# A change to a kernel

A Trainium2 kernel in Tile. Each change is traced through the code before it is run; then its result is given, and at the end why.

## The inputs

From the reference program:

~~~python
kernel_name = 'mk_adaln_ffn_d1_seqx_r2_f89b1b'
~~~

The reference program's inputs, by name, type and shape:

~~~text
x: float32 [8, 1024, 512]
cond_512: float32 [8, 256]
L0_cond_weight: float32 [512, 512]
L0_cond_bias: float32 [512]
L0_cond_affine_w: float32 [512, 256]
L0_cond_affine_b: float32 [512]
L0_ffn_router_w: float32 [64, 512]
L0_ffn_e_bias: float32 [64]
L0_ffn_gate_w: float32 [64, 512, 256]
L0_ffn_up_w: float32 [64, 512, 256]
L0_ffn_down_w: float32 [64, 256, 512]
L0_ffn_sh_gate_w: float32 [512, 1024]
L0_ffn_sh_up_w: float32 [512, 1024]
L0_ffn_sh_down_w: float32 [1024, 512]
~~~

## The kernel

This version passes the check below. Parts that the changes do not touch are left out, as marked.

~~~python
from collections import defaultdict, deque
from contextlib import ExitStack
import concourse.bass as bass
import concourse.tile as tile
from concourse import mybir
from concourse._compat import with_exitstack
from concourse.masks import make_identity
F32 = mybir.dt.float32
F32R = mybir.dt.float32r
BF16 = mybir.dt.bfloat16
I32 = mybir.dt.int32
AF = mybir.ActivationFunctionType
ALU = mybir.AluOpType
AX = mybir.AxisListType
SYNC = mybir.DependencyInfo(mybir.DependencyClass.Sync, mybir.DependencyReason.DATA)
P = 128
C = 512
NB8 = 8
TOK = 8192
NG = 16
E = 64
H = 256
HS = 1024
CAP = TOK
SLOTS = 6
T_ALL = 576
T_STATIC = 529
BLOCK = 8
AHEAD = 5
UNITS = (2.3, 2.3, 3.0, 3.6, 3.6, 3.4, 3.6, 3.6, 1.0)
@with_exitstack
def kernel_body(
    ctx: ExitStack,
    tc: tile.TileContext,
    x: bass.AP,
    cond_w: bass.AP,
    weight: bass.AP,
    bias: bass.AP,
    affine_w: bass.AP,
    affine_b: bass.AP,
    router_w: bass.AP,
    e_bias: bass.AP,
    gate_w: bass.AP,
    up_w: bass.AP,
    down_w: bass.AP,
    sh_gate_w: bass.AP,
    sh_up_w: bass.AP,
    sh_down_w: bass.AP,
    out: bass.AP,
):
    nc = tc.nc
    xf = x.rearrange("b l c -> (b l) c")
    EN = mybir.EngineType
    ordered = ExitStack()
    ordered.enter_context(tc.manual_schedule(engines={EN.PE, EN.Activation, EN.DVE, EN.SP}))
    dram = ctx.enter_context(tc.tile_pool(name="dram", bufs=1, space=bass.MemoryType.DRAM))
    wd = dram.tile([E, P, 6144], F32, name="wd")
    yd = dram.tile([TOK + P, C], F32, name="yd")
    tab = dram.tile([E * CAP + P, 2], I32, name="tab")
    const = ctx.enter_context(tc.tile_pool(name="const", bufs=1))
    psum = ctx.enter_context(tc.tile_pool(name="psum", bufs=1, space=bass.MemoryType.PSUM))
    def ps_gu(name):
        return psum.tile([P, 512], F32, tag="gu", bufs=2, name=name)
    def ps_dn(name):
        return psum.tile([P, 512], F32, tag="dn", bufs=4, name=name)
    def ps_tr(name):
        return psum.tile([P, 512], F32, tag="tr", bufs=1, name=name)
    def ps_rt(name):
        return psum.tile([P, 512], F32, tag="rt", bufs=1, name=name)
    idf = const.tile([P, P], F32, name="idf")
    make_identity(nc, idf)
    ones_bf = const.tile([P, P], BF16, name="ones_bf")
    nc.gpsimd.memset(ones_bf, 1.0)
    tri_bf = const.tile([P, P], BF16, name="tri_bf")
    nc.gpsimd.affine_select(
        tri_bf, ones_bf, pattern=[[1, P]], compare_op=ALU.is_gt, fill=0.0, base=0, channel_multiplier=-1
    )
    jmask = const.tile([P, 8, 8], F32, name="jmask")
    nc.gpsimd.memset(jmask, 0.0)
    for j in range(1, 8):
        nc.gpsimd.memset(jmask[:, j, 0:j], 1.0)
    base = const.tile([P, E], F32, name="base")
    base0 = const.tile([P, E], F32, name="base0")
    warm = const.tile([P, 1], F32, name="warm")
    ebias = const.tile([P, E], F32, name="ebias")
    tokid = const.tile([P, 4, 8], I32, name="tokid")
    nc.gpsimd.iota(tokid, pattern=[[P, 4], [0, 8]], base=0, channel_multiplier=1)
    low = const.tile([E, E], F32, name="low")
    onesf = const.tile([E, E], F32, name="onesf")
# ... lines 90 to 93 left out
    eid64 = const.tile([E, 1], F32, name="eid64")
    nc.gpsimd.iota(eid64, pattern=[[0, 1]], base=-64 * 64, channel_multiplier=64, allow_small_or_imprecise_dtypes=True)
    met = const.tile([P, T_ALL], I32, name="met")
    ntot = const.tile([1, 1], I32, name="ntot")
    mmul = const.tile([P, 1], F32, name="mmul")
    nc.vector.memset(mmul, 1.0)
    nc.vector.memset(mmul[0:1], float(P))
    madd = const.tile([P, 1], F32, name="madd")
    nc.vector.memset(madd, 0.0)
    nc.vector.memset(madd[0:1], float(E * CAP))
    rpool = ctx.enter_context(tc.tile_pool(name="rpool", bufs=1))
    apool = ctx.enter_context(tc.tile_pool(name="apool", bufs=1))
    wpool = ctx.enter_context(tc.tile_pool(name="wpool", bufs=1))
    wsl = wpool.tile([P, SLOTS, 6144], F32R, name="wsl")
    rest = wpool.tile([P, 4, 512], F32, name="rest")
# ... lines 109 to 113 left out
    def sh_fetch(j):
        fetched[j] = raws[0:3]
        for w_, rg in ((sh_gate_w, fetched[j][0]), (sh_up_w, fetched[j][1])):
            nc.sync.dma_start(
                rg.rearrange("p (c f) -> p c f", c=4), w_[:, j * P : j * P + P].rearrange("(c p) f -> p c f", p=P)
            )
        nc.sync.dma_start(fetched[j][2], sh_down_w[j * P : j * P + P, :])
    def sh_split(j):
        o = j % 2 * 3072
        gu = wsl[:, 2 + j // 2, o : o + 2048].rearrange("p (k b f) -> p k b f", k=2, b=2)
        dn = wsl[:, 2 + j // 2, o + 2048 : o + 3072].rearrange("p (b f) -> p b f", b=2)
        for raw, hi, lo in zip(fetched.pop(j), (gu[:, 0, 0], gu[:, 1, 0], dn[:, 0]), (gu[:, 0, 1], gu[:, 1, 1], dn[:, 1])):
            nc.scalar.copy(hi, raw)
            nc.vector.tensor_tensor(lo, raw, hi.bitcast(F32), ALU.subtract)
        shw[j] = (gu, dn)
    wth = wsl[:, 0, 4096:6144].rearrange("p (c f) -> p c f", c=4)
    wtl = wsl[:, 1, 0:2048].rearrange("p (c f) -> p c f", c=4)
    st = apool.tile([P, 4, NB8], F32, name="st")
    dt_ = apool.tile([P, 4, NB8], F32, name="dt_")
    bia = apool.tile([P, 4], F32, name="bia")
    rwt = apool.tile([P, 4, E], F32, name="rwt")
    xr = {}
    def x_load(g, t0=0, t1=4):
        xr.setdefault(g, [])
        for t in range(t0, t1):
            v = apool.tile([P, C], F32, tag="xy", bufs=4, name=f"xr_{g}_{t}")
            r = g * 512 + t * P
            nc.sync.dma_start(v, xf[r : r + P, :])
            xr[g].append(v)
    aw = []
    for q in range(2):
        a_ = apool.tile([P, 2, 256], F32, tag="xb", bufs=2, name=f"aw_{q}")
        nc.sync.dma_start(a_, affine_w[q * 256 : q * 256 + 256, :].rearrange("(q p) d -> p q d", p=P))
        aw.append(a_)
    cw = apool.tile([NB8, 256], F32, tag="sg", name="cw")
    nc.sync.dma_start(cw, cond_w)
    ab = apool.tile([P, 4], F32, name="ab")
    nc.sync.dma_start(ab, affine_b.rearrange("(q p) -> p q", p=P))
    wr = []
    for q in range(4):
        a_ = apool.tile([P, C], F32, tag="yh", bufs=4, name=f"wr_{q}")
        nc.sync.dma_start(a_, weight[q * P : q * P + P, :])
        wr.append(a_)
    x_load(0)
    nc.sync.dma_start(bia, bias.rearrange("(q p) -> p q", p=P))
    rw = apool.tile([E, C], F32, tag="hh", bufs=2, name="rw")
    nc.sync.dma_start(rw, router_w)
    nc.sync.dma_start(ebias, e_bias.rearrange("(o e) -> o e", o=1).to_broadcast((P, E)))
    awt = [apool.tile([P, C], F32, tag="yr", bufs=2, name=f"awt_{d}") for d in range(2)]
    setup = apool.tile([P, C], F32, tag="hl", bufs=2, name="setup")
    tmp_n = [0]
    def tmp(n, dt=F32):
        o = tmp_n[0]
        tmp_n[0] += n
        return setup[:, o : o + n].bitcast(dt)
    cwt = tmp(2 * NB8).rearrange("p (d b) -> p d b", d=2)
    for d in range(2):
        pt = ps_gu(f"pawt_{d}")
        for q in range(4):
            nc.tensor.transpose(pt[:, q * P : q * P + P], aw[q // 2][:, q % 2, d * P : d * P + P], idf)
        nc.scalar.copy(awt[d], pt)
        pc = ps_rt(f"pcwt_{d}")
        nc.tensor.transpose(pc[:, :NB8], cw[:, d * P : d * P + P], idf[:NB8, :NB8])
        nc.vector.tensor_copy(cwt[:, d, :], pc[:, :NB8])
    s2 = tmp(4 * NB8).rearrange("p (q b) -> p q b", q=4)
    wt2 = [apool.tile([P, C], F32, tag="yl", bufs=4, name=f"wt2_{cc}") for cc in range(4)]
    pwt = []
    for cc in range(4):
        if cc == 2:
            pst = ps_rt("pst")
            for q in range(4):
                for d in range(2):
                    nc.tensor.matmul(
                        pst[:, q * NB8 : q * NB8 + NB8],
                        awt[d][:, q * P : q * P + P],
                        cwt[:, d, :],
                        start=d == 0,
                        stop=d == 1,
                    )
            for q in range(4):
                nc.vector.tensor_scalar(
                    st[:, q, :], pst[:, q * NB8 : q * NB8 + NB8], 1.0 / 16.0, ab[:, q : q + 1], ALU.mult, ALU.add
                )
            nc.vector.tensor_tensor(s2, st, st, ALU.mult)
        pt = ps_dn(f"pwt_{cc}")
        for q in range(4):
            nc.tensor.transpose(pt[:, q * P : q * P + P], wr[q][:, cc * P : cc * P + P], idf)
        nc.scalar.copy(wth[:, cc, :], pt)
        nc.vector.tensor_tensor(wtl[:, cc, :], pt, wth[:, cc, :].bitcast(F32), ALU.subtract)
        pwt.append(pt)
    xh = [None] * 4
    xl = [None] * 4
    def xt(g, cc, bank):
        b = g // 2
        pt = bank(f"xt_{g}_{cc}")
        for t in range(4):
            nc.tensor.transpose(pt[:, t * P : t * P + P], xr[g][t][:, cc * P : cc * P + P], idf)
        h_ = wsl[:, 0, cc * 512 : cc * 512 + 512]
        l_ = wsl[:, 0, 2048 + cc * 512 : 2560 + cc * 512]
        s = st[:, cc, b : b + 1]
        nc.scalar.activation(h_, pt, AF.Copy, scale=s)
        nc.vector.scalar_tensor_tensor(l_, pt, s, h_.bitcast(F32), ALU.mult, ALU.subtract)
        xh[cc], xl[cc] = h_, l_
    for cc, bank in enumerate((ps_gu, ps_gu, ps_tr, ps_rt)):
        xt(0, cc, bank)
    for cc in range(4):
        nc.scalar.activation(wt2[cc], pwt[cc], AF.Square)
    def demodulation():
        pd = ps_dn("pd")
        for q in range(4):
            for cc in range(4):
                nc.tensor.matmul(
                    pd[:, q * NB8 : q * NB8 + NB8], wt2[cc][:, q * P : q * P + P], s2[:, cc, :], start=cc == 0, stop=cc == 3
                )
        dv = tmp(32)
        nc.vector.tensor_scalar(dv, pd[:, :32], 1e-8, None, ALU.add)
        dq = tmp(32)
        nc.scalar.activation(dq, dv, AF.Sqrt)
        nc.scalar.activation(warm, idf[:, 0:1], AF.Silu)
        d0 = tmp(32)
        nc.vector.reciprocal(d0, dq)
        d1 = tmp(32)
        nc.vector.tensor_tensor(d1, d0, d0, ALU.mult)
        nc.vector.tensor_tensor(d1, d1, dv, ALU.mult)
        nc.vector.tensor_scalar(d1, d1, -0.5, 1.5, ALU.mult, ALU.add)
        nc.vector.tensor_tensor(dt_.rearrange("p q b -> p (q b)"), d0, d1, ALU.mult)
        pr = ps_dn("pr")
        for cc in range(4):
            nc.tensor.transpose(pr[:, cc * E : cc * E + E], rw[:, cc * P : cc * P + P], idf[:E, :E])
        nc.vector.tensor_copy(rwt.rearrange("p c e -> p (c e)"), pr[:, : 4 * E])
    unit_raw = {}
    def unit_load(u):
        e, k = divmod(u, 6)
        raw = raws[u % 4]
        if k < 4:
            nc.sync.dma_start(raw[:, 0:H], gate_w[e, k * P : k * P + P, :])
            nc.sync.dma_start(raw[:, H : 2 * H], up_w[e, k * P : k * P + P, :])
        else:
            nc.sync.dma_start(raw, down_w[e, (k - 4) * P : (k - 4) * P + P, :])
        unit_raw[u] = raw
    def unit_split(u):
        raw = unit_raw.pop(u)
        sp_ = splits[u % 4]
        nc.scalar.copy(sp_[:, 0, :], raw)
        nc.vector.tensor_tensor(sp_[:, 1, :], raw, sp_[:, 0, :].bitcast(F32), ALU.subtract)
        return sp_
    n_units = 6 * E
    ustate = {"load": 0, "split": 0, "store": None, "acc": 0.0}
    def unit_step():
        if ustate["split"] >= n_units and ustate["store"] is None:
            return
        if ustate["store"] is not None:
            u, sp_ = ustate["store"]
            e, k = divmod(u, 6)
            nc.sync.dma_start(wd[e, :, k * 1024 : k * 1024 + 1024], sp_.rearrange("p b f -> p (b f)").bitcast(F32))
            ustate["store"] = None
        if ustate["split"] < ustate["load"]:
            u = ustate["split"]
            ustate["store"] = (u, unit_split(u))
            ustate["split"] += 1
        while ustate["load"] < min(n_units, ustate["split"] + 4):
            unit_load(ustate["load"])
            ustate["load"] += 1
    routing = deque()
    rate = [0.0]
    def advance():
        if routing:
            try:
                return next(routing[0])
            except StopIteration:
                routing.popleft()
        return False
    speed = [1]
    def fill(n=1, units=0.0):
        for _ in range(n * speed[0]):
            if advance():
                break
        ustate["acc"] += rate[0] * units
        while ustate["acc"] >= 1.0:
            ustate["acc"] -= 1.0
            unit_step()
    scatters = []
    def route(g, lg):
        sc = rpool.tile([P, 256], F32, tag="sc", name=f"sc_{g}")
        nc.scalar.activation(sc, lg[:, :256], AF.Sigmoid)
        nc.scalar.activation(warm, idf[:, 0:1], AF.Silu)
        sb = rpool.tile([P, 256], F32, tag="r1", name=f"sb_{g}")
# ... lines 301 to 308 left out
        h1 = rpool.tile([P, 32, 4], F32, tag="r2", name=f"h1_{g}")
        l1 = rpool.tile([P, 32, 4], F32, tag="r3", name=f"l1_{g}")
        nc.vector.tensor_tensor(h1, v[:, :, 0:4], v[:, :, 4:8], ALU.max)
        nc.vector.tensor_tensor(l1, v[:, :, 0:4], v[:, :, 4:8], ALU.min)
        h2 = rpool.tile([P, 32, 2], F32, tag="h2", name=f"h2_{g}")
        m2 = rpool.tile([P, 32, 2], F32, tag="m2", name=f"m2_{g}")
        l2 = rpool.tile([P, 32, 2], F32, tag="l2", name=f"l2_{g}")
# ... lines 316 to 320 left out
        h3 = rpool.tile([P, 32, 1], F32, tag="h3", name=f"h3_{g}")
        m3 = rpool.tile([P, 32, 1], F32, tag="m3", name=f"m3_{g}")
        l3 = rpool.tile([P, 32, 1], F32, tag="l3", name=f"l3_{g}")
# ... lines 324 to 327 left out
        gs = rpool.tile([P, 4, 8], F32, tag="gs", name=f"gs_{g}")
# ... lines 329 to 332 left out
        gt = rpool.tile([P, 4, 8, 8], F32, tag="r2", name=f"gt_{g}")
        ge = rpool.tile([P, 4, 8, 8], F32, tag="r3", name=f"ge_{g}")
# ... lines 335 to 347 left out
        cnt = rpool.tile([P, 32], F32, tag="cnt", name=f"cnt_{g}")
        nc.vector.tensor_reduce(cnt, gt.rearrange("p t j i -> p (t j) i"), AX.X, ALU.add)
        pen = rpool.tile([P, 32], F32, tag="pen", name=f"pen_{g}")
        nc.vector.tensor_scalar(pen, cnt, 3.5, -1.0e30, ALU.is_gt, ALU.mult)
        msk = rpool.tile([P, 256], F32, tag="r3", name=f"msk_{g}")
# ... lines 353 to 356 left out
        mx = rpool.tile([P, 32], F32, tag="mx", name=f"mx_{g}")
        mr = rpool.tile([P, 256], F32, tag="r2", name=f"mr_{g}")
# ... lines 359 to 366 left out
        sel = rpool.tile([P, 256], BF16, tag="sel", name=f"sel_{g}")
# ... lines 368 to 382 left out
        pos = rpool.tile([P, 256], F32, tag="r1", name=f"pos_{g}")
# ... lines 384 to 392 left out
        p8 = rpool.tile([P, 32], F32, tag="p8", name=f"p8_{g}")
        posi = rpool.tile([P, 32], I32, tag="posi", bufs=2, name=f"posi_{g}")
        vals = rpool.tile([P, 32, 2], I32, tag="vals", bufs=2, name=f"vals_{g}")
        nc.vector.tensor_scalar(vals[:, :, 0], tokid.rearrange("p a k -> p (a k)"), float(g * 512), None, ALU.add)
        jk = rpool.tile([P, 256], F32, tag="r2", name=f"jk_{g}")
        w8 = rpool.tile([P, 32], F32, tag="w8", name=f"w8_{g}")
        den = rpool.tile([P, 4], F32, tag="den", name=f"den_{g}")
        def place(t0, t1):
            d_ = den[:, t0:t1]
            w_ = w8[:, t0 * 8 : t1 * 8].rearrange("p (t k) -> p t k", k=8)
# ... lines 403 to 440 left out
    def front(m):
        tc.add_to_no_dep_group("front", m.ins)
        last_mm[0] = m.ins
    def cond_products(g, oc):
        p_ = (ps_tr, ps_rt, ps_gu, ps_gu)[oc](f"cond_{g}_{oc}")
        n = 0
        for a_, b_ in ((wth, xh), (wtl, xh), (wth, xl)):
            for cc in range(4):
                front(nc.tensor.matmul(p_, a_[:, cc, oc * P : oc * P + P], b_[cc], start=n == 0, stop=n == 11))
                n += 1
        free[0] = free[1] = last_mm[0]
        return p_
    def cond(g):
# ... lines 454 to 459 left out
        for oc in range(4):
            p_ = ps[oc] if g == 0 else cond_products(g, oc)
            yt = apool.tile([P, 512], F32, tag="xy", bufs=4, name=f"yt_{g}_{oc}")
            nc.scalar.activation(yt, p_, AF.Identity, bias=bia[:, oc : oc + 1], scale=dt_[:, oc, b : b + 1])
            nc.vector.tensor_scalar(yt, yt, 256.0, -256.0, ALU.min, ALU.max)
            yh = apool.tile([P, 512], F32R, tag="yh", bufs=4, name=f"yh_{g}_{oc}")
            yl = apool.tile([P, 512], F32R, tag="yl", bufs=4, name=f"yl_{g}_{oc}")
            nc.scalar.copy(yh, yt)
            nc.vector.tensor_tensor(yl, yt, yh.bitcast(F32), ALU.subtract)
            yts.append(yt)
            yhs.append(yh)
            yls.append(yl)
            if oc < 2:
                fill(0, UNITS[8])
        return yts, yhs, yls
    def rows(g, t, yts, lg):
        pt = ps_tr(f"yr_{g}_{t}")
        for oc in range(4):
            nc.tensor.transpose(pt[:, oc * P : oc * P + P], yts[oc][:, t * P : t * P + P], idf)
        for oc in range(4):
            nc.tensor.matmul(
                lg[:, t * E : t * E + E], yts[oc][:, t * P : t * P + P], rwt[:, oc, :], start=oc == 0, stop=oc == 3
            )
        yr = apool.tile([P, 512], F32, tag="yr", bufs=2, name=f"yr_{g}_{t}")
        nc.scalar.copy(yr, pt)
        r = g * 512 + t * P
        nc.sync.dma_start(yd[r : r + P, :], yr)
    def gu_half(g, j, half, yh, yl):
        gu = shw[j][0]
        p_ = ps_gu(f"gu_{g}_{j}_{half}")
        for n in range(12):
            cc, k = divmod(n, 3) if j == 0 and half == 0 else (n % 4, n // 4)
            b_, m_ = ((0, yh), (1, yh), (0, yl))[k]
            front(nc.tensor.matmul(p_, gu[:, half, b_, cc * P : cc * P + P], m_[cc], start=n == 0, stop=n == 11))
        return p_
    def gate(g, j, pg):
        sg = apool.tile([P, 512], F32, tag="sg", name=f"sg_{g}_{j}")
        nc.scalar.activation(sg, pg, AF.Silu)
        return sg
    def hidden(g, j, sg, pu):
        nc.vector.tensor_tensor(sg, sg, pu, ALU.mult)
        hh = apool.tile([P, 512], F32R, tag="hh", bufs=2, name=f"hh_{g}_{j}")
        hl = apool.tile([P, 512], F32R, tag="hl", bufs=2, name=f"hl_{g}_{j}")
        nc.scalar.copy(hh, sg)
        nc.vector.tensor_tensor(hl, sg, hh.bitcast(F32), ALU.subtract)
        return hh, hl
    def sh_down(j, pd_, hh, hl):
        dn = shw[j][1]
        for t in range(4):
            for n, (a_, b_) in enumerate(((hh, 0), (hh, 1), (hl, 0))):
                front(
                    nc.tensor.matmul(
                        pd_[t], a_[:, t * P : t * P + P], dn[:, b_, :], start=j == 0 and n == 0, stop=j == 7 and n == 2
                    )
                )
        free[2 + j // 2] = last_mm[0]
    xbs = {}
    def xb_load(g, t):
        r = g * 512 + t * P
        if t < 2:
            xb = apool.tile([P, 512], F32, tag="yr", bufs=2, name=f"xb_{g}_{t}")
        else:
            xb = apool.tile([P, 512], F32, tag="xb", bufs=2, name=f"xb_{g}_{t}")
        nc.sync.dma_start(xb, xf[r : r + P, :])
        xbs[g, t] = xb
    def shared_out(g, pd_):
        for t in range(4):
            r = g * 512 + t * P
            xb = xbs.pop((g, t))
            nc.vector.tensor_tensor(xb, pd_[t], xb, ALU.add)
            nc.sync.dma_start(out[r : r + P, :], xb)
    def tables():
        padrow = scratch[:, 0 : 2 * P].bitcast(I32).rearrange("p (j s) -> p j s", s=2)
# ... lines 533 to 535 left out
        nc.vector.memset(zeros, 0.0)
        zrow = zeros.unsqueeze(1).to_broadcast((P, C // P, P))
        nc.gpsimd.iota(padid, pattern=[[1, P]], base=TOK, channel_multiplier=0)
        nc.vector.tensor_copy(padrow[:, :, 0], padid)
        nc.sync.dma_start(yd[TOK : TOK + P, :].rearrange("p (a c) -> p a c", c=P), zrow)
        nc.sync.dma_start(out[TOK : TOK + P, :].rearrange("p (a c) -> p a c", c=P), zrow)
        nc.sync.dma_start(
            tab[E * CAP :, :].rearrange("(o j) s -> o (j s)", o=1), padrow[0:1].rearrange("p j s -> p (j s)")
        )
        return padrow
    def pad_table(padrow, a0, a1):
        nc.sync.dma_start(
            tab[0 : E * CAP, :].rearrange("(p a j) s -> p a (j s)", p=P, j=P)[:, a0:a1],
            padrow.rearrange("p j s -> p (j s)").unsqueeze(1).to_broadcast((P, a1 - a0, 2 * P)),
        )
    def plan():
        used = [0]
        def mt(n):
            o = used[0]
            used[0] += n
            return wsl[0:E, 0, o : o + n]
        sq = rpool.tile([P, 4, E], F32, tag="r3", name="plan_sq")
        sc_ = rpool.tile([P, 16], F32, name="plan_sc")
        col = iter(range(16))
        def one(dt=F32, rows=E):
            k = next(col)
            return sc_[0:rows, k : k + 1].bitcast(dt)
        irow = mt(T_ALL)
        nc.gpsimd.iota(irow, pattern=[[1, T_ALL]], base=0, channel_multiplier=0, allow_small_or_imprecise_dtypes=True)
        irow = irow.bitcast(F32)
        c_a, c_b, c_i, c_f = (mt(P) for _ in range(4))
# ... lines 567 to 586 left out
        pc = ps_tr("pntc")
# ... lines 588 to 596 left out
        c1 = sq[0:E, 1]
# ... lines 598 to 638 left out
        for a0, a1, bank in ((0, 512, ps_tr), (512, T_ALL, ps_rt)):
# ... lines 640 to 645 left out
    def routed(t0, t1, tag, relax):
        s_ = defaultdict(dict)
        done = {}
        def wload(i):
            e = nc.sync.value_load(met[32:33, i : i + 1], min_val=0, max_val=E - 1)
            s = nc.sync.value_load(met[64:65, i : i + 1], min_val=0, max_val=SLOTS - 1)
            f = nc.sync.value_load(met[96:97, i : i + 1], min_val=0, max_val=1)
            d = nc.sync.dma_start(
                wsl[:, bass.ds(s, 1), :].bitcast(F32), wd[bass.ds(e, 1)].rearrange("o p f -> p o f"), cond=f
            )
            s_[i]["w"] = d.ins
            if relax:
                prior = done[i - SLOTS] if i - SLOTS >= t0 else free[i]
                tc.add_manual_dep(d.ins, prior.name, SYNC, reason="slot is free")
                keep = [prior]
                tc.declare_no_dep(d.ins, group="front", keep=keep, reason="another slot")
                if done:
                    tc.declare_no_dep(d.ins, group=tag + "m", keep=keep, reason="another slot")
                if i > t0:
                    tc.declare_no_dep(d.ins, group=tag + "w", reason="another slot")
                tc.add_to_no_dep_group(tag + "w", d.ins)
        def gather(i):
            off = nc.sync.value_load(met[0:1, i : i + 1], min_val=0, max_val=E * CAP)
            ix = rpool.tile([P, 2], I32, tag="ix", bufs=8, name=f"ix_{i}")
            d = nc.sync.dma_start(ix, tab[bass.ds(off, P), :])
            if first_idx[0]:
                first_idx[0] = False
                for sc_ in scatters:
                    tc.add_manual_dep(d.ins, sc_.name, SYNC, reason="positions are written")
            xg = apool.tile([P, C], F32, tag="xy" if i % 8 < 4 else "yl", bufs=4, name=f"xg_{i}")
            nc.gpsimd.indirect_dma_start(xg, None, yd[:, :], bass.IndirectOffsetOnAxis(ap=ix[:, 0:1], axis=0))
            s_[i]["ix"], s_[i]["xg"] = ix, xg
        def turn(i):
            xg = s_[i]["xg"]
            pt = ps_tr(f"pt_{i}")
            for c in range(4):
                nc.tensor.transpose(pt[:, c * P : c * P + P], xg[:, c * P : c * P + P], idf)
            h_ = apool.tile([P, 512], F32R, tag="hh", bufs=2, name=f"gxh_{i}")
            l_ = apool.tile([P, 512], F32R, tag="hl", bufs=2, name=f"gxl_{i}")
            nc.scalar.copy(h_, pt)
            nc.vector.tensor_tensor(l_, pt, h_.bitcast(F32), ALU.subtract)
            s_[i]["x"] = (h_, l_)
        def slot_of(i):
            s_[i]["sl"] = nc.tensor.value_load(met[64:65, i : i + 1], min_val=0, max_val=SLOTS - 1)
        def up(i):
            h_, l_ = s_[i]["x"]
            if i == t0:
                slot_of(i)
            sl = s_[i]["sl"]
            mms = s_[i]["mm"] = []
            p_ = ps_gu(f"pg_{i}")
            n = 0
            for a_, b_ in ((h_, 0), (h_, 1), (l_, 0)):
                for c in range(4):
                    o = c * 1024 + b_ * 512
                    mms.append(
                        nc.tensor.matmul(
                            p_,
                            a_[:, c * P : c * P + P],
                            wsl[:, bass.ds(sl, 1), o : o + 512].rearrange("p o f -> p (o f)"),
                            start=n == 0,
                            stop=n == 11,
                        ).ins
                    )
                    n += 1
                    if n == 6 and i + 1 < t1:
                        slot_of(i + 1)
            sg = apool.tile([P, H], F32, tag="yr", bufs=2, name=f"gsg_{i}")
            nc.scalar.activation(sg, p_[:, 0:H], AF.Silu)
            hf = apool.tile([P, H], F32, tag="sg", name=f"ghf_{i}")
            nc.vector.tensor_tensor(hf, sg, p_[:, H : 2 * H], ALU.mult)
            s_[i]["h"] = hf
        def turn_h(i):
            hf = s_[i]["h"]
            pt = ps_rt(f"ph_{i}")
            for c in range(2):
                nc.tensor.transpose(pt[:, c * P : c * P + P], hf[:, c * P : c * P + P], idf)
            h_ = apool.tile([P, H], F32R, tag="yh", bufs=4, name=f"ghh_{i}")
            l_ = apool.tile([P, H], F32R, tag="yh", bufs=4, name=f"ghl_{i}")
            nc.scalar.copy(h_, pt[:, :H])
            nc.vector.tensor_tensor(l_, pt[:, :H], h_.bitcast(F32), ALU.subtract)
            s_[i]["hs"] = (h_, l_)
        def down(i):
            h_, l_ = s_[i]["hs"]
            sl = s_[i]["sl"]
            mms = s_[i]["mm"]
            p_ = ps_dn(f"po_{i}")
            n = 0
            for a_, b_ in ((h_, 0), (h_, 1), (l_, 0)):
                for c in range(2):
                    o = 4096 + c * 1024 + b_ * 512
                    mms.append(
                        nc.tensor.matmul(
                            p_,
                            a_[:, c * P : c * P + P],
                            wsl[:, bass.ds(sl, 1), o : o + 512].rearrange("p o f -> p (o f)"),
                            start=n == 0,
                            stop=n == 5,
                        ).ins
                    )
                    n += 1
            if relax:
                for q, m in enumerate(mms):
                    tc.add_to_no_dep_group(tag + "m", m)
                    if q == 0:
                        tc.add_manual_dep(m, s_[i]["w"].name, SYNC, reason="weights")
                    tc.declare_no_dep(m, group=tag + "w", keep=[s_[i]["w"]] if q == 0 else [], reason="another slot")
                done[i] = mms[-1]
            ix = s_[i]["ix"]
            o_ = rest[:, i % 4]
            nc.scalar.activation(o_, p_, AF.Copy, scale=ix[:, 1:2].bitcast(F32))
            nc.gpsimd.indirect_dma_start(
                out[:, :], bass.IndirectOffsetOnAxis(ap=ix[:, 0:1], axis=0), o_, None, compute_op=ALU.add
            )
        for i in range(t0, min(t0 + SLOTS - 2, t1)):
            wload(i)
        for i in range(t0, min(t0 + AHEAD, t1)):
            gather(i)
        turn(t0)
        yield
        for i in range(t0, t1 + 1):
            if i + AHEAD < t1:
                gather(i + AHEAD)
            if i + SLOTS - 2 < t1:
                wload(i + SLOTS - 2)
            if i < t1:
                up(i)
                if i + 1 < t1:
                    turn(i + 1)
            if i > t0:
                down(i - 1)
            if i < t1:
                turn_h(i)
    iot = tmp(E, I32)
    nc.gpsimd.iota(iot, pattern=[[CAP, E]], base=1, channel_multiplier=0)
    nc.vector.tensor_copy(base, iot)
    nc.vector.tensor_copy(base0, iot)
# ... lines 783 to 787 left out
    for g in range(NG):
        last = g == NG - 1
        yts, yhs, yls = ys
        lg = ps_rt(f"lg_{g}")
        pd_ = None
        hs = None
        for j in range(8):
# ... lines 795 to 813 left out
            if not last and j == 2:
                x_load(g + 1, 2, 4)
            if j > 0:
                if pd_ is None:
                    pd_ = [ps_dn(f"dn_{g}_{t}") for t in range(4)]
                sh_down(j - 1, pd_, *hs)
            hs = hidden(g, j, sg, pu)
            if g == 0 and j < 6:
                sh_split(j + 2)
            if g == 0 and j == 1:
                padrow = tables()
            if g == 0 and 1 <= j < 6:
                pad_table(padrow, (j - 1) * 7, min(j * 7, 32))
            if g >= NG - 2 and j == 0:
                speed[0] = 3 if last else 2
            if g == 0 and j == 5:
                rate[0] = 0.95
# ... lines 831 to 836 left out
                xb_load(g, j - 3)
            fill(2, UNITS[j] * 2 / 3)
            if not last and 3 <= j < 7:
                xt(g + 1, j - 3, ps_tr)
        if not last:
            while routing:
                advance()
            ys = cond(g + 1)
        else:
            while routing:
                advance()
            tiles = routed(0, T_STATIC, "r", True)
            next(tiles)
        sh_down(7, pd_, *hs)
        shared_out(g, pd_)
    ordered.close()
    ctx.enter_context(tc.manual_schedule())
    for _ in tiles:
        pass
    n_tiles = nc.values_load(ntot[0:1, 0:1], min_val=0, max_val=T_ALL)
    with ExitStack() as nest:
        for t in range(T_STATIC, T_ALL, BLOCK):
            nest.enter_context(tc.If(n_tiles > t))
            for _ in routed(t, min(t + BLOCK, T_ALL), f"b{t}", False):
                pass
_INS = [
    "x",
    "cond_512",
    "L0_cond_weight",
    "L0_cond_bias",
    "L0_cond_affine_w",
    "L0_cond_affine_b",
    "L0_ffn_router_w",
    "L0_ffn_e_bias",
    "L0_ffn_gate_w",
    "L0_ffn_up_w",
    "L0_ffn_down_w",
    "L0_ffn_sh_gate_w",
    "L0_ffn_sh_up_w",
    "L0_ffn_sh_down_w",
]
def kernel(**inputs):
    import numpy as _np
    import concourse.bacc as _bacc
    import concourse.tile as _tile
    from concourse import mybir as _mybir
    from concourse.bass_utils import run_bass_kernel_spmd as _run
    nc = _bacc.Bacc("TRN2", target_bir_lowering=False, num_devices=1)
    arrays, args = {}, []
    for name in _INS:
        a = _np.ascontiguousarray(inputs[name])
        arrays[f"in_{name}_dram"] = a
        args.append(nc.dram_tensor(f"in_{name}_dram", a.shape, _mybir.dt.from_np(a.dtype), kind="ExternalInput").ap())
    args.append(nc.dram_tensor("out_0_dram", (TOK + P, C), F32, kind="ExternalOutput").ap())
    with _tile.TileContext(nc) as tc:
        kernel_body(tc, *args)
    r = _run(nc, [arrays], core_ids=[0])
    return r.results[0]["out_0_dram"][:TOK].reshape(inputs["x"].shape)
~~~

## The check

Each version is built for the chip and then run in the instruction-level simulator with its race detector on. The run must end, and the outputs must be finite and agree with the reference within bounds. A version can fail by a data race, a semaphore race, a deadlock, NaN or inf, wrong values, a read of memory that it has not written, or a refusal by the build. The simulator fills memory that was never written with NaN and refuses most reads of bytes that still belong to an earlier tile. Tile gives a tile its slot at its first write; tiles of one tag take their slots in the order in which the code first writes them, while other ready work may be reordered; a deadlock over slots is found when the kernel is built.

## Change 1, to the kernel above

~~~diff
--- before.py
+++ after.py
@@ -9,6 +9,7 @@
 F32R = mybir.dt.float32r
 BF16 = mybir.dt.bfloat16
 I32 = mybir.dt.int32
+U16 = mybir.dt.uint16
 AF = mybir.ActivationFunctionType
 ALU = mybir.AluOpType
 AX = mybir.AxisListType
@@ -27,21 +28,22 @@
 T_STATIC = 529
 BLOCK = 8
 AHEAD = 5
+TURNS = 2
 UNITS = (2.3, 2.3, 3.0, 3.6, 3.6, 3.4, 3.6, 3.6, 1.0)
 @with_exitstack
 def kernel_body(
     ctx: ExitStack,
     tc: tile.TileContext,
     x: bass.AP,
-    cond_w: bass.AP,
-    weight: bass.AP,
+    x_t: bass.AP,
+    cond_t: bass.AP,
+    weight_t: bass.AP,
     bias: bass.AP,
-    affine_w: bass.AP,
+    affine_t: bass.AP,
     affine_b: bass.AP,
-    router_w: bass.AP,
+    router_t: bass.AP,
     e_bias: bass.AP,
-    gate_w: bass.AP,
-    up_w: bass.AP,
+    gate_up_w: bass.AP,
     down_w: bass.AP,
     sh_gate_w: bass.AP,
     sh_up_w: bass.AP,
@@ -49,13 +51,12 @@
     out: bass.AP,
 ):
     nc = tc.nc
-    xf = x.rearrange("b l c -> (b l) c")
     EN = mybir.EngineType
     ordered = ExitStack()
     ordered.enter_context(tc.manual_schedule(engines={EN.PE, EN.Activation, EN.DVE, EN.SP}))
     dram = ctx.enter_context(tc.tile_pool(name="dram", bufs=1, space=bass.MemoryType.DRAM))
     wd = dram.tile([E, P, 6144], F32, name="wd")
-    yd = dram.tile([TOK + P, C], F32, name="yd")
+    yd = dram.tile([TOK + P, 2, C], U16, name="yd")
     tab = dram.tile([E * CAP + P, 2], I32, name="tab")
     const = ctx.enter_context(tc.tile_pool(name="const", bufs=1))
     psum = ctx.enter_context(tc.tile_pool(name="psum", bufs=1, space=bass.MemoryType.PSUM))
@@ -133,33 +134,12 @@
     bia = apool.tile([P, 4], F32, name="bia")
     rwt = apool.tile([P, 4, E], F32, name="rwt")
     xr = {}
-    def x_load(g, t0=0, t1=4):
+    def x_load(g, c0=0, c1=4):
         xr.setdefault(g, [])
-        for t in range(t0, t1):
-            v = apool.tile([P, C], F32, tag="xy", bufs=4, name=f"xr_{g}_{t}")
-            r = g * 512 + t * P
-            nc.sync.dma_start(v, xf[r : r + P, :])
+        for cc in range(c0, c1):
+            v = apool.tile([P, 512], F32, tag="xy", bufs=4, name=f"xr_{g}_{cc}")
+            nc.sync.dma_start(v, x_t[cc * P : cc * P + P, g * 512 : g * 512 + 512])
             xr[g].append(v)
-    aw = []
-    for q in range(2):
-        a_ = apool.tile([P, 2, 256], F32, tag="xb", bufs=2, name=f"aw_{q}")
-        nc.sync.dma_start(a_, affine_w[q * 256 : q * 256 + 256, :].rearrange("(q p) d -> p q d", p=P))
-        aw.append(a_)
-    cw = apool.tile([NB8, 256], F32, tag="sg", name="cw")
-    nc.sync.dma_start(cw, cond_w)
-    ab = apool.tile([P, 4], F32, name="ab")
-    nc.sync.dma_start(ab, affine_b.rearrange("(q p) -> p q", p=P))
-    wr = []
-    for q in range(4):
-        a_ = apool.tile([P, C], F32, tag="yh", bufs=4, name=f"wr_{q}")
-        nc.sync.dma_start(a_, weight[q * P : q * P + P, :])
-        wr.append(a_)
-    x_load(0)
-    nc.sync.dma_start(bia, bias.rearrange("(q p) -> p q", p=P))
-    rw = apool.tile([E, C], F32, tag="hh", bufs=2, name="rw")
-    nc.sync.dma_start(rw, router_w)
-    nc.sync.dma_start(ebias, e_bias.rearrange("(o e) -> o e", o=1).to_broadcast((P, E)))
-    awt = [apool.tile([P, C], F32, tag="yr", bufs=2, name=f"awt_{d}") for d in range(2)]
     setup = apool.tile([P, C], F32, tag="hl", bufs=2, name="setup")
     tmp_n = [0]
     def tmp(n, dt=F32):
@@ -167,57 +147,54 @@
         tmp_n[0] += n
         return setup[:, o : o + n].bitcast(dt)
     cwt = tmp(2 * NB8).rearrange("p (d b) -> p d b", d=2)
+    nc.sync.dma_start(cwt, cond_t.rearrange("(d p) b -> p d b", p=P))
+    awt = []
     for d in range(2):
-        pt = ps_gu(f"pawt_{d}")
-        for q in range(4):
-            nc.tensor.transpose(pt[:, q * P : q * P + P], aw[q // 2][:, q % 2, d * P : d * P + P], idf)
-        nc.scalar.copy(awt[d], pt)
-        pc = ps_rt(f"pcwt_{d}")
-        nc.tensor.transpose(pc[:, :NB8], cw[:, d * P : d * P + P], idf[:NB8, :NB8])
-        nc.vector.tensor_copy(cwt[:, d, :], pc[:, :NB8])
+        a_ = apool.tile([P, C], F32, tag="yr", bufs=2, name=f"awt_{d}")
+        nc.sync.dma_start(a_, affine_t[d * P : d * P + P, :])
+        awt.append(a_)
+    ab = apool.tile([P, 4], F32, name="ab")
+    nc.sync.dma_start(ab, affine_b.rearrange("(q p) -> p q", p=P))
+    wr = []
+    for cc in range(4):
+        a_ = apool.tile([P, C], F32, tag="yh", bufs=4, name=f"wr_{cc}")
+        nc.sync.dma_start(a_, weight_t[cc * P : cc * P + P, :])
+        wr.append(a_)
+    x_load(0)
+    nc.sync.dma_start(bia, bias.rearrange("(q p) -> p q", p=P))
+    nc.sync.dma_start(rwt, router_t.rearrange("(c p) e -> p c e", p=P))
+    nc.sync.dma_start(ebias, e_bias.rearrange("(o e) -> o e", o=1).to_broadcast((P, E)))
+    pst = ps_rt("pst")
+    for q in range(4):
+        for d in range(2):
+            nc.tensor.matmul(
+                pst[:, q * NB8 : q * NB8 + NB8], awt[d][:, q * P : q * P + P], cwt[:, d, :], start=d == 0, stop=d == 1
+            )
+    for q in range(4):
+        nc.vector.tensor_scalar(
+            st[:, q, :], pst[:, q * NB8 : q * NB8 + NB8], 1.0 / 16.0, ab[:, q : q + 1], ALU.mult, ALU.add
+        )
     s2 = tmp(4 * NB8).rearrange("p (q b) -> p q b", q=4)
     wt2 = [apool.tile([P, C], F32, tag="yl", bufs=4, name=f"wt2_{cc}") for cc in range(4)]
-    pwt = []
+    nc.vector.tensor_tensor(s2, st, st, ALU.mult)
     for cc in range(4):
-        if cc == 2:
-            pst = ps_rt("pst")
-            for q in range(4):
-                for d in range(2):
-                    nc.tensor.matmul(
-                        pst[:, q * NB8 : q * NB8 + NB8],
-                        awt[d][:, q * P : q * P + P],
-                        cwt[:, d, :],
-                        start=d == 0,
-                        stop=d == 1,
-                    )
-            for q in range(4):
-                nc.vector.tensor_scalar(
-                    st[:, q, :], pst[:, q * NB8 : q * NB8 + NB8], 1.0 / 16.0, ab[:, q : q + 1], ALU.mult, ALU.add
-                )
-            nc.vector.tensor_tensor(s2, st, st, ALU.mult)
-        pt = ps_dn(f"pwt_{cc}")
-        for q in range(4):
-            nc.tensor.transpose(pt[:, q * P : q * P + P], wr[q][:, cc * P : cc * P + P], idf)
-        nc.scalar.copy(wth[:, cc, :], pt)
-        nc.vector.tensor_tensor(wtl[:, cc, :], pt, wth[:, cc, :].bitcast(F32), ALU.subtract)
-        pwt.append(pt)
+        nc.scalar.copy(wth[:, cc, :], wr[cc])
+        nc.vector.tensor_tensor(wtl[:, cc, :], wr[cc], wth[:, cc, :].bitcast(F32), ALU.subtract)
     xh = [None] * 4
     xl = [None] * 4
-    def xt(g, cc, bank):
+    def xt(g, cc):
         b = g // 2
-        pt = bank(f"xt_{g}_{cc}")
-        for t in range(4):
-            nc.tensor.transpose(pt[:, t * P : t * P + P], xr[g][t][:, cc * P : cc * P + P], idf)
+        v = xr[g][cc]
         h_ = wsl[:, 0, cc * 512 : cc * 512 + 512]
         l_ = wsl[:, 0, 2048 + cc * 512 : 2560 + cc * 512]
         s = st[:, cc, b : b + 1]
-        nc.scalar.activation(h_, pt, AF.Copy, scale=s)
-        nc.vector.scalar_tensor_tensor(l_, pt, s, h_.bitcast(F32), ALU.mult, ALU.subtract)
+        nc.scalar.activation(h_, v, AF.Copy, scale=s)
+        nc.vector.scalar_tensor_tensor(l_, v, s, h_.bitcast(F32), ALU.mult, ALU.subtract)
         xh[cc], xl[cc] = h_, l_
-    for cc, bank in enumerate((ps_gu, ps_gu, ps_tr, ps_rt)):
-        xt(0, cc, bank)
     for cc in range(4):
-        nc.scalar.activation(wt2[cc], pwt[cc], AF.Square)
+        xt(0, cc)
+    for cc in range(4):
+        nc.scalar.activation(wt2[cc], wr[cc], AF.Square)
     def demodulation():
         pd = ps_dn("pd")
         for q in range(4):
@@ -237,17 +214,12 @@
         nc.vector.tensor_tensor(d1, d1, dv, ALU.mult)
         nc.vector.tensor_scalar(d1, d1, -0.5, 1.5, ALU.mult, ALU.add)
         nc.vector.tensor_tensor(dt_.rearrange("p q b -> p (q b)"), d0, d1, ALU.mult)
-        pr = ps_dn("pr")
-        for cc in range(4):
-            nc.tensor.transpose(pr[:, cc * E : cc * E + E], rw[:, cc * P : cc * P + P], idf[:E, :E])
-        nc.vector.tensor_copy(rwt.rearrange("p c e -> p (c e)"), pr[:, : 4 * E])
     unit_raw = {}
     def unit_load(u):
         e, k = divmod(u, 6)
         raw = raws[u % 4]
         if k < 4:
-            nc.sync.dma_start(raw[:, 0:H], gate_w[e, k * P : k * P + P, :])
-            nc.sync.dma_start(raw[:, H : 2 * H], up_w[e, k * P : k * P + P, :])
+            nc.sync.dma_start(raw, gate_up_w[e, k * P : k * P + P, :])
         else:
             nc.sync.dma_start(raw, down_w[e, (k - 4) * P : (k - 4) * P + P, :])
         unit_raw[u] = raw
@@ -480,10 +452,12 @@
             nc.tensor.matmul(
                 lg[:, t * E : t * E + E], yts[oc][:, t * P : t * P + P], rwt[:, oc, :], start=oc == 0, stop=oc == 3
             )
-        yr = apool.tile([P, 512], F32, tag="yr", bufs=2, name=f"yr_{g}_{t}")
-        nc.scalar.copy(yr, pt)
+        yr = apool.tile([P, 2, 512], U16, tag="yr", bufs=2, name=f"yr_{g}_{t}")
+        halves = pt.bitcast(U16).rearrange("p (c h) -> p h c", h=2)
+        nc.scalar.copy(yr[:, 0], halves[:, 1])
+        nc.vector.tensor_copy(yr[:, 1], halves[:, 0])
         r = g * 512 + t * P
-        nc.sync.dma_start(yd[r : r + P, :], yr)
+        nc.sync.dma_start(yd[r : r + P], yr)
     def gu_half(g, j, half, yh, yl):
         gu = shw[j][0]
         p_ = ps_gu(f"gu_{g}_{j}_{half}")
@@ -520,7 +494,7 @@
             xb = apool.tile([P, 512], F32, tag="yr", bufs=2, name=f"xb_{g}_{t}")
         else:
             xb = apool.tile([P, 512], F32, tag="xb", bufs=2, name=f"xb_{g}_{t}")
-        nc.sync.dma_start(xb, xf[r : r + P, :])
+        nc.sync.dma_start(xb, x[r : r + P, :])
         xbs[g, t] = xb
     def shared_out(g, pd_):
         for t in range(4):
@@ -537,7 +511,9 @@
         zrow = zeros.unsqueeze(1).to_broadcast((P, C // P, P))
         nc.gpsimd.iota(padid, pattern=[[1, P]], base=TOK, channel_multiplier=0)
         nc.vector.tensor_copy(padrow[:, :, 0], padid)
-        nc.sync.dma_start(yd[TOK : TOK + P, :].rearrange("p (a c) -> p a c", c=P), zrow)
+        nc.sync.dma_start(
+            yd[TOK : TOK + P].rearrange("p h c -> p (h c)").rearrange("p (a c) -> p a c", c=2 * P), zrow.bitcast(U16)
+        )
         nc.sync.dma_start(out[TOK : TOK + P, :].rearrange("p (a c) -> p a c", c=P), zrow)
         nc.sync.dma_start(
             tab[E * CAP :, :].rearrange("(o j) s -> o (j s)", o=1), padrow[0:1].rearrange("p j s -> p (j s)")
@@ -672,18 +648,25 @@
                 first_idx[0] = False
                 for sc_ in scatters:
                     tc.add_manual_dep(d.ins, sc_.name, SYNC, reason="positions are written")
-            xg = apool.tile([P, C], F32, tag="xy" if i % 8 < 4 else "yl", bufs=4, name=f"xg_{i}")
-            nc.gpsimd.indirect_dma_start(xg, None, yd[:, :], bass.IndirectOffsetOnAxis(ap=ix[:, 0:1], axis=0))
+            xg = apool.tile([P, 2 * C], U16, tag="xy", bufs=4, name=f"xg_{i}")
+            nc.gpsimd.indirect_dma_start(
+                xg, None, yd.rearrange("r h c -> r (h c)"), bass.IndirectOffsetOnAxis(ap=ix[:, 0:1], axis=0)
+            )
             s_[i]["ix"], s_[i]["xg"] = ix, xg
         def turn(i):
-            xg = s_[i]["xg"]
-            pt = ps_tr(f"pt_{i}")
-            for c in range(4):
-                nc.tensor.transpose(pt[:, c * P : c * P + P], xg[:, c * P : c * P + P], idf)
+            xt_ = apool.tile([P, 8, P], U16, tag="yl", bufs=4, name=f"xt_{i}")
+            nc.sync.dma_start(xt_, s_[i]["xg"], transpose=True)
+            s_[i]["xt"] = xt_.rearrange("p k t -> p (k t)")
+        def words(i):
+            xt_ = s_[i]["xt"]
+            w_ = rest[:, 3]
+            halves = w_.bitcast(U16).rearrange("p (t h) -> p h t", h=2)
+            nc.vector.tensor_copy(halves[:, 1], xt_[:, 0:512])
+            nc.vector.tensor_copy(halves[:, 0], xt_[:, 512:1024])
             h_ = apool.tile([P, 512], F32R, tag="hh", bufs=2, name=f"gxh_{i}")
             l_ = apool.tile([P, 512], F32R, tag="hl", bufs=2, name=f"gxl_{i}")
-            nc.scalar.copy(h_, pt)
-            nc.vector.tensor_tensor(l_, pt, h_.bitcast(F32), ALU.subtract)
+            nc.scalar.copy(h_, w_)
+            nc.vector.tensor_tensor(l_, w_, h_.bitcast(F32), ALU.subtract)
             s_[i]["x"] = (h_, l_)
         def slot_of(i):
             s_[i]["sl"] = nc.tensor.value_load(met[64:65, i : i + 1], min_val=0, max_val=SLOTS - 1)
@@ -752,7 +735,7 @@
                     tc.declare_no_dep(m, group=tag + "w", keep=[s_[i]["w"]] if q == 0 else [], reason="another slot")
                 done[i] = mms[-1]
             ix = s_[i]["ix"]
-            o_ = rest[:, i % 4]
+            o_ = rest[:, i % 3]
             nc.scalar.activation(o_, p_, AF.Copy, scale=ix[:, 1:2].bitcast(F32))
             nc.gpsimd.indirect_dma_start(
                 out[:, :], bass.IndirectOffsetOnAxis(ap=ix[:, 0:1], axis=0), o_, None, compute_op=ALU.add
@@ -761,17 +744,21 @@
             wload(i)
         for i in range(t0, min(t0 + AHEAD, t1)):
             gather(i)
-        turn(t0)
+        for i in range(t0, min(t0 + TURNS, t1)):
+            turn(i)
+        words(t0)
         yield
         for i in range(t0, t1 + 1):
             if i + AHEAD < t1:
                 gather(i + AHEAD)
+            if i + TURNS < t1:
+                turn(i + TURNS)
             if i + SLOTS - 2 < t1:
                 wload(i + SLOTS - 2)
             if i < t1:
                 up(i)
                 if i + 1 < t1:
-                    turn(i + 1)
+                    words(i + 1)
             if i > t0:
                 down(i - 1)
             if i < t1:
@@ -837,7 +824,7 @@
                 xb_load(g, j - 3)
             fill(2, UNITS[j] * 2 / 3)
             if not last and 3 <= j < 7:
-                xt(g + 1, j - 3, ps_tr)
+                xt(g + 1, j - 3)
         if not last:
             while routing:
                 advance()
@@ -859,34 +846,39 @@
             nest.enter_context(tc.If(n_tiles > t))
             for _ in routed(t, min(t + BLOCK, T_ALL), f"b{t}", False):
                 pass
-_INS = [
-    "x",
-    "cond_512",
-    "L0_cond_weight",
-    "L0_cond_bias",
-    "L0_cond_affine_w",
-    "L0_cond_affine_b",
-    "L0_ffn_router_w",
-    "L0_ffn_e_bias",
-    "L0_ffn_gate_w",
-    "L0_ffn_up_w",
-    "L0_ffn_down_w",
-    "L0_ffn_sh_gate_w",
-    "L0_ffn_sh_up_w",
-    "L0_ffn_sh_down_w",
-]
+def layout(inputs):
+    import numpy as _np
+    v = {k: _np.asarray(a) for k, a in inputs.items()}
+    x = v["x"].reshape(TOK, C)
+    arrays = {
+        "x": x,
+        "x_t": x.T,
+        "cond_t": v["cond_512"].T,
+        "weight_t": v["L0_cond_weight"].T,
+        "bias": v["L0_cond_bias"],
+        "affine_t": v["L0_cond_affine_w"].T,
+        "affine_b": v["L0_cond_affine_b"],
+        "router_t": v["L0_ffn_router_w"].T,
+        "e_bias": v["L0_ffn_e_bias"],
+        "gate_up": _np.concatenate([v["L0_ffn_gate_w"], v["L0_ffn_up_w"]], axis=2),
+        "down": v["L0_ffn_down_w"],
+        "sh_gate": v["L0_ffn_sh_gate_w"],
+        "sh_up": v["L0_ffn_sh_up_w"],
+        "sh_down": v["L0_ffn_sh_down_w"],
+    }
+    return {f"in_{k}_dram": _np.ascontiguousarray(a) for k, a in arrays.items()}
 def kernel(**inputs):
     import numpy as _np
     import concourse.bacc as _bacc
     import concourse.tile as _tile
     from concourse import mybir as _mybir
     from concourse.bass_utils import run_bass_kernel_spmd as _run
+    arrays = layout(inputs)
     nc = _bacc.Bacc("TRN2", target_bir_lowering=False, num_devices=1)
-    arrays, args = {}, []
-    for name in _INS:
-        a = _np.ascontiguousarray(inputs[name])
-        arrays[f"in_{name}_dram"] = a
-        args.append(nc.dram_tensor(f"in_{name}_dram", a.shape, _mybir.dt.from_np(a.dtype), kind="ExternalInput").ap())
+    args = [
+        nc.dram_tensor(name, a.shape, _mybir.dt.from_np(a.dtype), kind="ExternalInput").ap()
+        for name, a in arrays.items()
+    ]
     args.append(nc.dram_tensor("out_0_dram", (TOK + P, C), F32, kind="ExternalOutput").ap())
     with _tile.TileContext(nc) as tc:
         kernel_body(tc, *args)
~~~

### Trace

1. The diff, hunk by hunk.
 - `U16` and `TURNS = 2` are added; the arguments become host-laid-out arrays.
 - `yd` becomes U16 `[TOK + P, 2, C]`, still 2048 bytes a row.
 - `x_load` loads `x_t` blocks into tag `xy`. The loads into tags `xb`, `sg` and `hh` go; `awt`, `cwt`, `wr` and `rwt` are loaded directly.
 - `pst` moves up; the `pwt`, `pawt`, `pcwt` and `pr` banks go. `xt` reads SBUF and loses its bank.
 - `unit_load` makes one DMA from `gate_up_w`.
 - `rows` writes two U16 halves and `tables` zeroes `yd` as U16.
 - `gather` uses only tag `xy`, 4 slots. `turn` becomes a DMA transpose into tag `yl`. `words` rebuilds fp32 in `rest[:, 3]`. `o_` rotates over `rest[:, 0..2]`.
 - The loops call `turn` two ahead and `words` one ahead. `layout` builds the arrays.

2. Host layout. Argument order is x, x_t, cond_t, weight_t, bias, affine_t, affine_b, router_t, e_bias, gate_up, down, three shared weights, then out. `layout` inserts the same order. `gate_up` is `[64, 512, 512]` with gate in columns 0..255 and up in 256..511, which is what the two old DMAs put into `raw`.

3. Setup shapes. `affine_t` is `[256, 512]`, so `awt[d]` is rows d*128.., as the old transposes gave. `cond_t` as `p d b` gives `[128, 2, 8]`. `weight_t` rows cc*128.. equal the old `pwt[cc]`. `router_t` as `p c e` equals the old `rwt`. Every one is written by DMA before its first traced reader. `tmp` takes 16 + 32 + 4*32 = 176 of 512 columns beside `iot`'s 64, so `setup` holds.

4. Do `wr` and `wt2` get overwritten early? `wr` holds all four `yh` slots; its readers are the split and the Square, both traced before `yh_0_0` is written. `wt2` holds `yl` until `pd`'s matmuls. Part of `cond` is left out, but the tags and slots are as in the kernel before the change.

5. `xt`. `xr[g][cc]` has channel partitions and 512 tokens, the same layout as the old `pt`. At j=2 the call `x_load(g + 1, 2, 4)` now means blocks 2 and 3; `xt(g + 1, 0)` comes at j=3, after it. The scale `st[:, cc, b:b+1]` is per channel, so it fits. All operands are in SBUF starting at partition 0, the inputs as F32 and the outputs as F32R.

6. `rows`. `pt.bitcast(U16)` is `[P, 1024]`; `(c h)` with h=2 puts the low half at h=0 on a little-endian word. `yr[:, 0]` receives the high halves and `yr[:, 1]` the low ones. Reads from PSUM may have any dtype at element alignment, as the Trainium skill's PSUM page states, and the output is SBUF, so the 4-byte write rule is not touched. U16 values pass through fp32 exactly, being below 2^24.

7. Question: ScalarE and VectorE now both read bank `tr`, with no data dependence between the reads. The PSUM page counts read against read as a collision. Tile's bank tracker serialises any same-bank pair of two engines within a tensor, reads included, so the two copies are ordered. This closes.

8. Zeroing. `yd[TOK:TOK+P]` becomes `[P, 1024]`, then `[P, 4, 256]`. `zrow` is `[P, 4, 128]` F32 with a zero step in the middle; as U16 it is `[P, 4, 256]`. Shapes match, and a source may repeat.

9. Transpose. `xg` is `[128, 1024]` U16; `xt_[p, k, t] = xg[t, k*128 + p]`. Blocks k=0..3 are high halves of channels k*128+p, k=4..7 low halves. `words` puts `xt_[:, 0:512]` in h=1 and the rest in h=0, so word c*128+t is channel c*128+p of token t, exactly the old `pt`. The Trainium skill's DMA page asks for HWDGE, an SBUF destination, a 2-byte dtype and partitions in 16s: SP, `xt_`, U16 and 128 satisfy it. Only SP transposes, so there is one stream; the gather is plain and there are no remote writes.

10. Does the transpose read `xg` too early? The gather writes tile `xg_i` and `turn(i)` reads that tile; Tile waits on the full count. `xt_` has 4 `yl` slots: `xt_4` needs `words(0)`, traced in the prologue, while `turn(4)` is in trip 2. Middle trip i=100: `turn(102)` needs `words(98)`, traced in trip 97.

11. Five gathers ahead over four `xy` slots: is there a cycle? In the prologue `xg_4` needs the slot of `xg_0`, freed by `turn(0)`, which is traced after `gather(4)`. On Pool the order is gather 0, 1, 2, 3, 4; on SP it is index loads 0..4, then `turn(0)`. The index load of tile 4 writes `ix`, not `xg`, so SP is not held by the missing slot. Of the gathers, `turn(0)` waits only for gather 0, ahead of gather 4 on Pool. Pool therefore stalls at gather 4, SP reaches `turn(0)`, and the slot comes free.

12. Later trips. Trip 0: `xg_5` needs `turn(1)`, in the prologue. Trip i: `xg_{i+5}` needs `turn(i+1)`, traced a trip earlier. Last: `xg_528` in trip 523 needs `turn(524)` of trip 522; `turn(528)` is in trip 526. In a block such as 529..536, the fifth gather, 533, again waits for `turn(529)`, in the same acyclic way. The order is per engine, so the fully manual phase closes too, provided slot assignment follows engine queues rather than one global order. That proviso is the residual risk.

13. `rest[:, 3]`. `words(i+1)` rewrites it after ScalarE's copy and VectorE's subtract of tile i; both are tracked readers. `o_` uses i % 3, so it never touches row 3, and reuse after three tiles waits for the accumulate DMA's read. The definitions of `raws`, `scratch` and `splits` are left out; any use of `rest` there is tracked by the same tile.

14. `hh` and `hl` in the prologue. `words(0)` takes the older slot, of `hh_15_6`, whose `sh_down(6)` is traced earlier; `sh_down(7)` reads the other slot. `words(1)` comes after `sh_down(7)`. `xt_0` and `xt_1` take `yl_15` slots, whose `gu_half` readers precede.

15. Weights. `wload(i+4)` still waits on `done[i-2]`, set in trip i-1. SP may wait in `turn(i+2)` before `wload`, but that gather was issued three trips before and needs nothing from `wload`. No new cycle.

16. Weighing: no fault stands. The riskiest new access is the gather of the fifth tile into four slots; it is closed by `nc.sync.dma_start(xt_, s_[i]["xg"], transpose=True)`, which SP reaches without the fifth gather. The three-dimensional transpose destination is the second risk, for which the layout is consistent. A pass is expected.

Verdict before the run: it passes the check (chance of passing: 70 in 100).

### Result

The version passed the check.

## Why change 1 passed

A near version deadlocked:

~~~text
DeadlockException: Deadlock detected!
Tile gx_0_13961 (needed by I-13962, InstTensorCopy from kernel.py::664) is waiting for a slot of tag 'xb' of pool 'apool' (bufs=2); all of that tag's slots are held by xb_15_2_13676, xb_15_3_13723.
If the tiles on a line above must be live at the same time, raise bufs= for their tag or give some of them another tag.
  line 883, in kernel: with _tile.TileContext(nc) as tc:
~~~

From that version to this one:

~~~diff
--- before.py
+++ after.py
@@ -660,5 +660,5 @@
         def words(i):
             xt_ = s_[i]["xt"]
-            w_ = apool.tile([P, 512], F32, tag="xb", bufs=2, name=f"gx_{i}")
+            w_ = rest[:, 3]
             halves = w_.bitcast(U16).rearrange("p (t h) -> p h t", h=2)
             nc.vector.tensor_copy(halves[:, 1], xt_[:, 0:512])
@@ -736,5 +736,5 @@
                 done[i] = mms[-1]
             ix = s_[i]["ix"]
-            o_ = rest[:, i % 4]
+            o_ = rest[:, i % 3]
             nc.scalar.activation(o_, p_, AF.Copy, scale=ix[:, 1:2].bitcast(F32))
             nc.gpsimd.indirect_dma_start(
~~~

The tightest place is the prologue of `routed`. In the last group `next(tiles)` runs `words(t0)` before `sh_down(7, pd_, *hs)` and `shared_out(g, pd_)`, and `ordered` keeps VectorE in code order. Whatever `words(0)` writes must therefore be free before `shared_out` runs.

In the passing version `w_ = rest[:, 3]` is a row of a tile allocated once, so the first `nc.vector.tensor_copy(halves[:, 1], xt_[:, 0:512])` asks for no slot. `o_ = rest[:, i % 3]` stays in rows 0 to 2.

The near version took `w_` from tag `xb` with `bufs=2`. Its message says that `gx_0_13961`, needed by I-13962, an InstTensorCopy, waits while `xb_15_2_13676` and `xb_15_3_13723` hold both slots. Those tiles are last used in `shared_out`, by `nc.vector.tensor_tensor(xb, pd_[t], xb, ALU.add)` and the store after it. That add stands behind the waiting copy on VectorE, so neither can go first. The message gives the tag and holders; the VectorE order comes from the code and its manual schedule. That build ended without a program.

On a chip. No chip run of this version is shown, and a pass in the simulator leaves that open.

The trace in hindsight. Steps 13 and 14 together decide it: step 13 places the words in row 3 of `rest`, away from `o_`, and step 14 checks the `hh`, `hl` and `yl` slots in the prologue. Neither says that the row saves `words(0)` from a slot held until `shared_out`. Step 16 instead ranks the fifth gather as riskiest; the near run broke at the word buffer.

The recounts hold: 176 columns in step 3, `done[i-2]` in step 15, `turn(524)` in trip 522.

Steps 4 and 13 touch left-out lines, and step 12's proviso on slot order was a guess. The pass settles, for the build and simulator, that proviso, the U16 transpose into a three-dimensional tile and the two PSUM copies.

To carry over. When a pipeline's prologue is issued before the previous phase's last consumers on an engine kept in code order, check for each tile it first writes on that engine that enough of the tag's slot holders have their last readers earlier in that order, or that the buffer needs no slot.
